# A change to a kernel

A Trainium2 kernel in Tile. Each change is traced through the code before it is run; then its result is given, and at the end why.

## The kernel

This version passes the check below. Parts that the changes do not touch are left out, as marked.

~~~python
import bisect
import heapq
import math
from contextlib import ExitStack
import numpy as np
import concourse.bass as bass
import concourse.tile as tile
from concourse import mybir
from concourse._compat import with_exitstack
from concourse.masks import make_identity
F32 = mybir.dt.float32
BF16 = mybir.dt.bfloat16
I32 = mybir.dt.int32
AF = mybir.ActivationFunctionType
ALU = mybir.AluOpType
AX = mybir.AxisListType
PSUM = bass.MemoryType.PSUM
P = 128
NB, T, D = 32, 128, 128
SIZES = (2, 2, 2, 4, 4, 4, 4, 4, 4, 2)
FIRST = tuple(sum(SIZES[:g]) for g in range(len(SIZES)))
NG = len(SIZES)
GB = max(SIZES)
assert sum(SIZES) == NB
H, DH = 16, 8
XH, XD = 16, 64
E, FF = 8, 512
NF = FF // P
# ... lines 29 to 31 left out
WINDOW = 64
COLS = {}
for _name, _n in (("mix_r", 1), ("mix_k", 1), ("mix_v", 1), ("mix_g", 1), ("mix_w", 1),
                  ("gn_w", 1), ("gn_b", 1), ("bq", 8), ("bk", 8),
                  ("bv", 8), ("gq", 1), ("lbq", 1), ("gk", 1), ("lbk", 1)):
    _at = sum(n for _, n in COLS.values())
# ... lines 38 to 50 stand in the diff
    def __init__(self, pool, tag, bufs, shape, name, dt=F32):
        self.pool, self.tag, self.bufs, self.shape, self.name, self.dt = pool, tag, bufs, shape, name, dt
        self.ap, self.left, self.held, self.follow = None, 0, False, []
    def __call__(self):
# ... lines 55 to 60 stand in the diff
    SWITCH, KEEP = 0.13, 0.0
    def __init__(self):
        self.ops, self.seen, self.at, self.size = [], {}, 0.0, 1.0
    def op(self, eng, weight, fn, r=(), w=(), land=0.0, at=None, mode=None):
        i = len(self.ops)
        deps, tiles = set(), []
        for keys, write in ((r, False), (w, True)):
            for key in keys:
                key, part = key if isinstance(key, tuple) and isinstance(key[0], (Ring, str)) else (key, None)
# ... lines 70 to 86 left out
        after = [[] for _ in range(n)]
# ... lines 88 to 93 left out
        engines = sorted({o[0] for o in self.ops})
        ready = {e: [] for e in engines}
        free_at = dict.fromkeys(engines, 0.0)
        room, events, order, t = {}, [], [], 0.0
        turns, modes = {}, dict.fromkeys(engines)
# ... lines 99 to 108 left out
        given = dict.fromkeys(turns, 0)
# ... lines 110 to 177 left out
def decoder_kernel(ctx: ExitStack, tc: tile.TileContext, a: dict, out: bass.AP):
    nc = tc.nc
    vec, act, pool, pe, sync = nc.vector, nc.scalar, nc.gpsimd, nc.tensor, nc.sync
    const = ctx.enter_context(tc.tile_pool(name="const", bufs=1))
    ps_big = ctx.enter_context(tc.tile_pool(name="ps_big", bufs=2, space=PSUM))
    ps_one = ctx.enter_context(tc.tile_pool(name="ps_one", bufs=4, space=PSUM))
    loads = []
    layer0 = ExitStack()
    const0 = layer0.enter_context(tc.tile_pool(name="const0", bufs=1))
    def load(name, shape, src, at=0.0, pool=const):
        t = pool.tile(shape, F32, tag=name, name=name)
        loads.append((at, name, t, src))
        return t
    x = []
    xv = a["x"].rearrange("b t d -> t b d")
    ov = out.rearrange("b t d -> t b d")
    for g in range(NG):
        xg = const.tile([P, SIZES[g], D], F32, tag=f"x{g}", name=f"x{g}")
# ... lines 196 to 210 stand in the diff
    wproj = load("wproj", [P, 2, D], a["woT"].rearrange("(c p) n -> p c n", p=P), at=3)
    fw = load("fw", [P, D], a["fw"], at=3)
    fdw = load("fdw", [P, 4], a["fdw"], at=3)
    def col(name, i=0):
        at, n = COLS[name]
        assert i < n
        return cols[:, at + i : at + i + 1]
    def row(name):
        at, n = ROWS[name]
        return rows[:, at : at + n]
    ident = const.tile([P, P], F32, tag="ident", name="ident")
# ... lines 222 to 239 left out
    vec.scalar_tensor_tensor(out=cenp, in0=hmp.unsqueeze(1).to_broadcast([P, DH, H]),
                             scalar=-1.0 / DH, in1=ident.rearrange("p (d h) -> p d h", h=H),
                             op0=ALU.mult, op1=ALU.add)
    center = const.tile([P, H, DH], F32, tag="center", name="center")
    vec.scalar_tensor_tensor(out=center, in0=hm.unsqueeze(2).to_broadcast([P, H, DH]),
                             scalar=-1.0 / DH, in1=ident.rearrange("p (h d) -> p h d", d=DH),
                             op0=ALU.mult, op1=ALU.add)
# ... lines 247 to 259 left out
    pool.iota(rank, pattern=[[-1, E]], base=E, channel_multiplier=0,
              allow_small_or_imprecise_dtypes=True)
    ut = const.tile([P, P], BF16, tag="ut", name="ut")
    pool.memset(ut, 1.0)
    pool.affine_select(out=ut, in_=ut, pattern=[[1, P]], compare_op=ALU.is_ge, fill=0.0,
                       base=-1, channel_multiplier=-1)
    ones16 = const.tile([P, P], BF16, tag="ones16", name="ones16")
    pool.memset(ones16, 1.0)
# ... lines 268 to 281 stand in the diff
    vec.memset(half[:, 1:2], 0.5 * math.exp(-0.5))
    gn2 = const.tile([P, 2], F32, tag="gn2", name="gn2")
    vec.tensor_scalar_mul(gn2[:, 0:1], col("gn_w"), 0.5)
    vec.tensor_scalar_mul(gn2[:, 1:2], col("gn_b"), 0.5)
    bq8 = const.tile([P, 8], F32, tag="bq8", name="bq8")
# ... lines 287 to 291 left out
    plan = None
    def V(weight, fn, r=(), w=()):
        plan.op("DVE", weight, fn, r, w)
    def A(weight, fn, r=(), w=()):
        plan.op("ACT", weight, fn, r, w)
    def G(weight, fn, r=(), w=(), land=0.0):
        plan.op("POOL", weight, fn, r, w, land)
    def M(weight, fn, r=(), w=(), mode=None):
        plan.op("PE", weight, fn, r, w, mode=mode)
    def S(weight, fn, r=(), w=(), land=3.0):
        plan.op("SP", weight, fn, r, w, land)
    def big(name):
        return Ring(ps_big, "big", 2, [P, 2, 512], name)
    def one(shape, name):
        return Ring(ps_one, "one", 4, shape, name)
    def xk(g):
        return f"x{g}"
    small, work = None, None
    def sm(shape, tag, name, bufs=3, dt=F32):
        return Ring(small, tag, bufs, shape, name, dt)
    def wt(shape, tag, name, bufs=2, dt=F32):
        return Ring(work, tag, bufs, shape, name, dt)
    def statistics(g, tag):
        mv = sm([P, SIZES[g], 2], f"{tag}_mv", f"{tag}_mv{g}", 2)
        ve, rstd, off = (sm([P, SIZES[g]], f"{tag}_{n}", f"{tag}_{n}{g}", 2) for n in ("ve", "rstd", "off"))
# ... lines 317 to 322 left out
        size, plan.size = plan.size, 1.0
        for i in range(SIZES[g]):
            V(0.45, moments(i), [(xk(g), i)], [(mv, i)])
        plan.size = size
        V(0.3, lambda: vec.tensor_scalar_add(ve(), mv()[:, :, 1], LN_EPS), [mv], [ve])
        G(1.0, lambda: pool.tensor_tensor(rstd(), ve(), mhalf[:, 0:SIZES[g]], ALU.pow), [ve], [rstd])
        V(0.3, lambda: vec.scalar_tensor_tensor(out=off(), in0=mv()[:, :, 0], scalar=-1.0, in1=rstd(),
                                                op0=ALU.mult, op1=ALU.mult), [mv, rstd], [off])
# ... lines 331 to 341 stand in the diff
        def fn():
            for i in range(SIZES[g]):
                act.activation(xn()[:, i], x[g][:, i], AF.Identity, scale=rstd()[:, i : i + 1],
                               bias=off()[:, i : i + 1])
        A(1.95, fn, [xk(g), rstd, off], [xn])
# ... lines 347 to 361 left out
        for _ in range(3):
            E(4 * weight, step, [var], [y, t])
    def turn4(g, src, view, name):
        ps = one([P, SIZES[g], T], name)
# ... lines 366 to 370 left out
    def turned(g, src, view, name, tag, bufs=2):
        ps = turn4(g, src, view, f"{name}p")
        t = wt([P, SIZES[g], T], tag, name, bufs)
        A(0.6, lambda: act.copy(t(), ps()), [ps], [t])
        return t
# ... lines 376 to 379 left out
    def add_bias(g, name):
        G(1.27, lambda: pool.tensor_add(x[g], x[g], row(name).unsqueeze(1).to_broadcast([P, SIZES[g], D])),
          ["rows"], [xk(g)])
    def project(g, src, w, name, keys=()):
        y_ps = one([P, SIZES[g], D], name)
        def fn():
            for b in range(SIZES[g]):
# ... lines 387 to 393 stand in the diff
    def rwkv(g):
        start, n = plan.at, SIZES[g]
        early = g < 3
        def w(i):
            return rw[:, i, :]
        def ring(tag, name=None, bufs=1, shape=(P, SIZES[g], T)):
            return wt(list(shape), tag, f"{name or tag}{g}", bufs)
        xn = normal(g, "rw")
        xp = ring("xp", shape=(P, SIZES[g], T + 1))
        ps = turn4(g, xn, same, f"rw_xnp{g}")
# ... lines 404 to 415 left out
        dd = ring("dd")
# ... lines 417 to 421 left out
        dx, la, lb = ring("dx"), ring("la"), ring("lb")
# ... lines 423 to 483 left out
        plan.at = start + 0.2 + SIZES[g] / 5
# ... lines 485 to 497 left out
        rstd = sm([P, SIZES[g], H], "gn_rstd", f"gn_rstd{g}", 1)
# ... lines 499 to 509 left out
    def load_ctxT(g, tag):
        t = wt([P, SIZES[g], T], "ctxT", f"{tag}_ctxT{g}")
        S(0.5, lambda: sync.dma_start(out=t(), in_=a["ctxT"][:, FIRST[g] * T : (FIRST[g] + SIZES[g]) * T]
                                      .rearrange("p (b t) -> p b t", t=T)), [], [t])
        return t
    def value_bias():
# ... lines 516 to 524 stand in the diff
            for c in range(8):
                pe.matmul(ps(), rep()[:, c], wo[:, c], start=(c == 0), stop=(c == 7))
        M(2.05, fn, [rep, "wo"], [ps])
        V(0.3, lambda: vec.tensor_add(row("wo_b"), row("wo_b"), ps()), [ps], ["rows"])
    def xattn0(g):
        start, n = plan.at, SIZES[g]
        plan.at = start - 0.95
        cT = load_ctxT(g, "xa")
        plan.at = start - 1.5
        xn = normal(g, "xa")
        xnT = turned(g, xn, same, f"xa_xnT{g}", "xa_xnT", 1)
# ... lines 536 to 588 left out
        plan.at = start + n / 4
        y_ps = one([P, n, D], f"xy{g}")
# ... lines 591 to 593 left out
        size, plan.size = plan.size, 1.0
        for b in range(n):
            M(1.85, lambda b=b: out_proj(b), [*outs, "wo"], [(y_ps, b)])
        plan.size = size
        residual(g, y_ps)
    def slot(g, c, b0, q, k, sums):
        m = f"{g}_{c}_{b0}"
        sc = big(f"sc{m}")
# ... lines 602 to 610 left out
        nm = sm([P, 2, 2], "nm", f"nm{m}")
        V(1.22, lambda: vec.tensor_reduce(nm(), sc().rearrange("p j (b k) -> p j b k", k=2 * T), AX.X,
                                          ALU.max, negate=True), [sc], [nm])
        e = wt([P, 2, 2, 2, T], "e", f"e{m}", 3)
        eT = wt([P, 2, 2, 2, T], "eT", f"eT{m}", 3)
        for par in range(2):
            def exps(par=par):
                for b in range(2):
# ... lines 619 to 625 stand in the diff
                    for b in range(2):
                        pe.transpose(tr()[:, half, b], e()[:, par, b, half], ident)
            M(0.44, turn, [(e, par)], [tr])
            if par:
                A(0.6, lambda tr=tr: act.copy(eT()[:, 1], tr()), [tr], [(eT, 1)])
# ... lines 631 to 653 stand in the diff
                pe.matmul(lg_ps()[:, b], xnT()[:, b], rwt, start=True, stop=True)
        M(0.95, logits, [xnT, "rwt"], [lg_ps])
        def st(shape, tag, dt=F32):
            return sm(shape, tag, f"{tag}{g}", 2, dt)
# ... lines 658 to 671 stand in the diff
                                                op0=ALU.mult, op1=ALU.add), [hot1, lg], [rest])
        m2, hot2 = first_max(rest, 2)
# ... lines 674 to 703 stand in the diff
                plan.at = base + 0.1 * (2 * b + i)
                def scatter(b=b, i=i):
                    at = slots[:, i, b0 + b : b0 + b + 1]
                    pool.tensor_copy(at, place[:, i, b0 + b : b0 + b + 1])
# ... lines 708 to 829 stand in the diff
    NVX = 3
# ... lines 831 to 837 stand in the diff
                                                  start=True, stop=True), [t], [ps2])
            V(0.2, lambda w=w, ps2=ps2: vec.tensor_copy(w, ps2()), [ps2], ["wqkv"])
    vxs = []
    def pad_values():
# ... lines 842 to 849 left out
        xnT = turned(g, normal(g, "sa"), same, f"sa_xnT{g}", "xnT")
# ... lines 851 to 853 left out
        size, plan.size = plan.size, 1.0
# ... lines 855 to 860 left out
        plan.size = size
# ... lines 862 to 865 left out
        E, eng, size = (V, vec, 0.6) if g < LEAD else (G, pool, 1.0)
# ... lines 867 to 892 left out
        xnT = turned(g, normal(g, "wa"), same, f"wa_xnT{g}", "xnT")
        add_bias(g, "b_proj")
        return xnT, cT, hqs, vx, vkey, band
    def attention(m, b, qT, kT, headmask, vx, vkey, mask, o):
        n = plan.at
        plan.at = n - 1.2
        km = wt([P, 4, T], "km", f"km{m}")
# ... lines 900 to 916 left out
        for half in range(2):
            def sc(half=half):
                return scs[half]().rearrange("p j (h k) -> p (j h) k", k=T)
            plan.at = n - 1.2
            nm = sm([P, 8], "nm16", f"nm16_{m}_{half}")
            e = wt([P, 8, T], "e16", f"e16_{m}_{half}", 4)
            V(1.22, lambda nm=nm, sc=sc: vec.tensor_reduce(nm(), sc(), AX.X, ALU.max, negate=True),
# ... lines 924 to 930 stand in the diff
                tr = one([P, 4, T], f"tr16_{m}_{half}_{j}")
                def turn(j=j, tr=tr, e=e):
                    for i in range(4):
                        pe.transpose(tr()[:, i], e()[:, 4 * j + i], ident)
                M(0.44, turn, [e], [tr])
# ... lines 936 to 942 left out
        plan.at = n
# ... lines 944 to 949 left out
        M(0.44, turn_back, [avs], [ot])
        rs = sm([P, H], "rs16", f"rs16_{m}")
        def normalise():
            oh = ot().rearrange("p i (j c) -> p (i j) c", c=VP)
            vec.reciprocal(rs(), oh[:, :, DH])
# ... lines 955 to 963 stand in the diff
            vec.tensor_scalar_max(amax(), amax(), 1e-30)
            vec.tensor_single_scalar(amax().bitcast(I32), amax().bitcast(I32), 0x7F800000, ALU.bitwise_and)
            factor(scale(), amax())
            vec.reciprocal(inv(), scale())
        V(1.3 + 1.0 * w, scales, [src], [amax, scale, inv])
        def inverse():
            pool.tensor_mul(t(), view(src()), bc(inv(), 32))
            pool.tensor_scalar(t(), t(), 6.0, -6.0, ALU.min, ALU.max)
        G(3.6 * w, inverse, [src, inv], [t])
        def steps():
            vec.tensor_single_scalar(c().bitcast(I32), t().bitcast(I32), 0x7F800000, ALU.bitwise_and)
            vec.tensor_scalar(c(), c(), 1.0, 4.0, ALU.max, ALU.min)
        V(0.2 + 1.3 * w, steps, [t], [c])
        def rounds():
            vec.scalar_tensor_tensor(out=t(), in0=c(), scalar=RND, in1=t(), op0=ALU.mult, op1=ALU.add)
            vec.scalar_tensor_tensor(out=t(), in0=c(), scalar=-RND, in1=t(), op0=ALU.mult, op1=ALU.add)
        V(0.3 + 2.0 * w, rounds, [c], [t])
        G(2.5 * w, lambda: pool.tensor_mul(t(), t(), bc(scale(), 32)), [scale], [t])
        return t
    fwt = {}
    def ffn_weights():
        for name, src, n in (("fw_f", fdw, 4), ("fa_f", row("d_act"), 1)):
            f = fwt[name] = const.tile([P, n], F32, tag=name, name=name)
# ... lines 987 to 997 stand in the diff
        V(0.2, lambda: vec.tensor_copy(fwt["T"], ps()), [ps], ["fwqT"])
    def ffn(g):
        xn = normal(g, "ff")
        add_bias(g, "f_b")
# ... lines 1002 to 1007 left out
    engines = {ET.PE, ET.DVE, ET.Activation, ET.Pool, ET.SP}
    plan = Plan()
    with tc.tile_pool(name="small0", bufs=1) as small, tc.tile_pool(name="work0", bufs=1) as work:
        for at, name, t, src in loads:
# ... lines 1012 to 1016 left out
        plan.at = -0.5
        value_bias()
        for g in range(NG):
            plan.at, plan.size = FIRST[g] / 4 - 1.7, SIZES[g] / 4
            rwkv(g)
            if g == 0:
                plan.at, plan.size = 0.3, 1.0
                clear()
            plan.at, plan.size = FIRST[g] / 4, SIZES[g] / 4
# ... lines 1026 to 1043 stand in the diff
            jobs += [("sa", g + 1)] * (g + 1 < NG) + [("wa", g)]
# ... lines 1045 to 1051 stand in the diff
            o = wt([P, SIZES[g], H, DH], "o16", f"{tag}_o{g}")
            plan.size = 1.0
            for b in range(SIZES[g]):
                plan.at = n
# ... lines 1056 to 1063 left out
        with tc.manual_schedule(engines=engines):
            plan.run()
def _layout(i):
# ... lines 1067 to 1069 left out
    rw = [f["L0_attn_ddlerp_w"].T] + [across(f[f"L0_attn_{n}_w"]).T for n in "kgw"]
    rw += [across(f["L0_attn_out_w"].T), f["L0_attn_r_w"].T, f["L0_attn_v_w"].T]
    c = {f"mix_{m}": f[f"L0_attn_mix_{m}"] for m in "rkvgw"}
    c |= {"gn_w": across(f["L0_attn_gn_weight"]), "gn_b": across(f["L0_attn_gn_bias"]),
# ... lines 1074 to 1080 stand in the diff
        "ctx": f["ctx_1024"],
        "ctxT": f["ctx_1024"].reshape(NB * T, D).T,
# ... lines 1083 to 1088 stand in the diff
        "mkT": f["L0_xattn_mk"][0].T,
        "mv": f["L0_xattn_mv"][0],
        "wo": f["L0_xattn_wo_w"],
        "routerT": f["L0_ffn_router_w"].T,
# ... lines 1093 to 1116 left out
~~~

## The check

Each version is built for the chip and then run in the instruction-level simulator with its race detector on. The run must end, and the outputs must be finite and agree with the reference within bounds. A version can fail by a data race, a semaphore race, a deadlock, NaN or inf, wrong values, a read of memory that it has not written, or a refusal by the build. The simulator fills memory that was never written with NaN and refuses most reads of bytes that still belong to an earlier tile. Tile gives a tile its slot at its first write; tiles of one tag take their slots in the order in which the code first writes them, while other ready work may be reordered; a deadlock over slots is found when the kernel is built. The race detector takes semaphore waits and drains, with what follows from them, as order. Queue order serves between TensorE's matmuls and transposes, except in the row-tile case below; on another engine it does not order a compute instruction's write after an earlier compute instruction's read, whatever the distance. It also counts as data races, when nothing orders them, two engines on one PSUM bank and 32-partition quadrant, reads included; two matmuls from different row tiles of one tiling mode into one bank and quadrant; and two Pool instructions in which different Q7 cores both read or both write the same 16 partitions, the cores being counted from each operand's start partition. A wait on an engine's compute instruction covers its earlier compute instructions. Most reads of SBUF or PSUM bytes last written under another tensor's name are refused, padding included.

## Change 1, to the kernel above

~~~diff
--- before.py
+++ after.py
@@ -38,13 +38,16 @@
     COLS[_name] = (_at, _n)
 NCOL = sum(n for _, n in COLS.values())
 ROWS = {}
-for _name, _n in (("bv", XH * XD), ("wo_b", D), ("bo", D), ("b_proj", D), ("f_b", D), ("d_act", 1)):
+for _name, _n in (("wo_b", D), ("bo", D), ("b_proj", D), ("f_b", D), ("d_act", 1)):
     _at = sum(n for _, n in ROWS.values())
     ROWS[_name] = (_at, _n)
 NROW = sum(n for _, n in ROWS.values())
 CAP = NB * T
 BLK = 2 * P
 NBLK = (2 * CAP + E * (BLK - 1)) // BLK
+BLK1 = (2 * FIRST[-1] * T - E * (BLK - 1)) // BLK
+LEVELS = CAP // BLK
+ROW = D + 4
 RW_DD, RW_K, RW_G, RW_W, RW_OUT, RW_R, RW_V = range(7)
 NRW = 7
 class Ring:
@@ -55,6 +58,8 @@
         if self.ap is None:
             self.ap = self.pool.tile(self.shape, self.dt, tag=self.tag, bufs=self.bufs, name=self.name)
         return self.ap
+class Given:
+    space = None
 class Plan:
     HANDOVER = {("PE", "ACT"): 0.2, ("PE", "DVE"): 0.2, ("DVE", "PE"): 0.13, ("DVE", "ACT"): 0.17,
                 ("DVE", "POOL"): 0.2, ("ACT", "DVE"): 0.07, ("ACT", "POOL"): 0.15, ("POOL", "DVE"): 0.05}
@@ -196,15 +201,15 @@
         x.append(xg)
     for g in range(NG):
         loads.append((FIRST[g] / 4 - 1.9, f"x{g}", x[g], xv[:, FIRST[g] : FIRST[g] + SIZES[g], :]))
-    rw = load("rw", [P, NRW, D], a["rw"], at=-1.89, pool=const0)
+    rw = load("rw", [P, NRW, D], a["rw"], at=-1.89)
     cols = const.tile([P, NCOL], F32, tag="cols", name="cols")
     sync.dma_start(out=cols, in_=a["cols"])
-    wk = load("wk", [P, XH * XD], a["wk"], at=-1.0, pool=const0)
-    wv = load("wv", [P, XH * XD], a["wv"], at=-0.97, pool=const0)
-    wq = load("wq", [P, XH * XD], a["wq"], at=-0.98, pool=const0)
+    wk = load("wk", [P, XH * XD], a["wk"], at=-1.0)
+    wv = load("wv", [P, XH * XD], a["wv"], at=-0.97)
+    wq = load("wq", [P, XH * XD], a["wq"], at=-0.98)
     rows = load("rows", [P, NROW], a["rows"].partition_broadcast(P), at=-0.96)
-    mkT = load("mkT", [P, 8, T], a["mkT"].rearrange("(c p) m -> p c m", p=P), at=-0.95, pool=const0)
-    mvx = load("mvx", [P, XH, XD], a["mv"].rearrange("p (h d) -> p h d", d=XD), at=-0.94, pool=const0)
+    mkT = load("mkT", [P, 8, T], a["mkT"].rearrange("(c p) m -> p c m", p=P), at=-0.95)
+    mvx = load("mvx", [P, XH, XD], a["mv"].rearrange("p (h d) -> p h d", d=XD), at=-0.94)
     wo = load("wo", [P, 8, D], a["wo"].rearrange("(c p) n -> p c n", p=P), at=-0.93, pool=const0)
     rwt = load("rwt", [P, E], a["routerT"], at=0.9, pool=const0)
     wqkv = load("wqkv", [P, 3 * D], a["wqkvT"], at=3)
@@ -268,14 +273,28 @@
     region = const.tile([P, 1, E], F32, tag="region", name="region")
     pool.iota(region, pattern=[[CAP, E]], base=0, channel_multiplier=0,
               allow_small_or_imprecise_dtypes=True)
-    blkno = const.tile([1, NBLK, 1], F32, tag="blkno", name="blkno")
-    pool.iota(blkno, pattern=[[1, NBLK]], base=0, channel_multiplier=0,
+    level = const0.tile([P, LEVELS + 1, E], F32, tag="level", name="level")
+    pool.iota(level, pattern=[[1, LEVELS + 1], [0, E]], base=-1, channel_multiplier=0,
+              allow_small_or_imprecise_dtypes=True)
+    expert = const0.tile([P, LEVELS + 1, E], F32, tag="expert", name="expert")
+    pool.iota(expert, pattern=[[0, LEVELS + 1], [1, E]], base=0, channel_multiplier=0,
+              allow_small_or_imprecise_dtypes=True)
+    begins = const0.tile([P, LEVELS + 1, E], F32, tag="begins", name="begins")
+    pool.iota(begins, pattern=[[BLK, LEVELS + 1], [CAP, E]], base=-BLK - E * CAP, channel_multiplier=0,
+              allow_small_or_imprecise_dtypes=True)
+    ones = const0.tile([P, (LEVELS + 1) * E], F32, tag="ones", name="ones")
+    pool.memset(ones, 1.0)
+    turn_no = const0.tile([P, 1], F32, tag="turn_no", name="turn_no")
+    pool.iota(turn_no, pattern=[[0, 1]], base=1, channel_multiplier=1,
+              allow_small_or_imprecise_dtypes=True)
+    token = const0.tile([P, NB], F32, tag="token", name="token")
+    pool.iota(token, pattern=[[T, NB]], base=1, channel_multiplier=1,
               allow_small_or_imprecise_dtypes=True)
     dram = ctx.enter_context(tc.tile_pool(name="dram", bufs=1, space=bass.MemoryType.DRAM))
-    xreg = dram.tile([E * CAP, D], F32, tag="xreg", name="xreg")
-    yblk = dram.tile([NBLK * BLK, D], F32, tag="yblk", name="yblk")
+    xreg = dram.tile([E * CAP + BLK, ROW], F32, tag="xreg", name="xreg")
+    ytok = dram.tile([1 + 2 * NB * T, D], F32, tag="ytok", name="ytok")
     spill = {n: dram.tile([P, GB * T], F32, tag=f"spill_{n}", name=f"spill_{n}") for n in "vr"}
-    zero = const0.tile([P, 512], F32, tag="zero", name="zero")
+    zero = const.tile([P, 4 * ROW], F32, tag="zero", name="zero")
     pool.memset(zero, 0.0)
     half = const.tile([P, 2], F32, tag="half", name="half")
     vec.memset(half[:, 0:1], 0.5)
@@ -331,11 +350,11 @@
         return rstd, off
     def normal(g, tag, bufs=1):
         rstd, off = statistics(g, tag)
-        xn = wt([P, SIZES[g], D], f"{tag}_xn", f"{tag}_xn{g}", bufs)
+        xn = wt([P, SIZES[g], ROW if tag == "moe" else D], f"{tag}_xn", f"{tag}_xn{g}", bufs)
         if tag in ("rw", "xa", "moe"):
             def scale():
                 for i in range(SIZES[g]):
-                    pool.tensor_scalar(xn()[:, i], x[g][:, i], rstd()[:, i : i + 1], off()[:, i : i + 1],
+                    pool.tensor_scalar(xn()[:, i, 0:D], x[g][:, i], rstd()[:, i : i + 1], off()[:, i : i + 1],
                                        ALU.mult, ALU.add)
             G(2.0, scale, [xk(g), rstd, off], [xn])
             return xn
@@ -387,7 +406,7 @@
                 pe.matmul(y_ps()[:, b], src()[:, b], w, start=True, stop=True)
         M(1.0, fn, [src, *keys], [y_ps])
         residual(g, y_ps)
-    sel = const0.tile([P, DH, DH, H], F32, tag="sel", name="sel")
+    sel = const.tile([P, DH, DH, H], F32, tag="sel", name="sel")
     for j in range(DH):
         pool.tensor_copy(sel[:, j], ident.rearrange("p (h j) -> p j h", j=DH)[:, j].unsqueeze(1)
                          .to_broadcast([P, DH, H]))
@@ -516,9 +535,10 @@
         ps = one([P, D], "bv_ps")
         bk = cols[:, COLS["bk"][0] : COLS["bk"][0] + 8]
         V(1.2, lambda: vec.tensor_sub(mkT, mkT, bc(bk, T)), [], ["mkT"])
-        rep = wt([P, 8, T], "e", "bv_rep", 3)
+        bvr, rep = wt([P, XH * XD], "e", "bv_row", 3), wt([P, 8, T], "e", "bv_rep", 3)
+        S(1.3, lambda: sync.dma_start(out=bvr(), in_=a["bvrow"].partition_broadcast(P)), [], [bvr], 2.2)
         V(1.2, lambda: vec.tensor_sub(mvx.rearrange("p h d -> p (h d)"), mvx.rearrange("p h d -> p (h d)"),
-                                      row("bv")), ["rows"], ["mvx"])
+                                      bvr()), [bvr], ["mvx"])
         at = COLS["bv"][0]
         G(2.0, lambda: pool.tensor_copy(rep(), bc(cols[:, at : at + 8], T)), [], [rep])
         def fn():
@@ -619,7 +639,7 @@
                     act.activation(e()[:, par, b], sc()[:, par, b * 2 * T : (b + 1) * 2 * T]
                                    .rearrange("p (c k) -> p c k", k=T), AF.Exp, bias=nm()[:, par, b : b + 1],
                                    accum_out=sums()[:, b0 + b, par : par + 1])
-            A(1.37, exps, [sc, nm], [(e, par), (sums, (par, b0))])
+            A(1.37, exps, [sc, nm], [(e, par), (sums, (par, b0)), ("exp", (m, par))])
             tr = one([P, 2, 2, T], f"tr{m}_{par}")
             def turn(par=par, tr=tr):
                 for half in range(2):
@@ -631,23 +651,28 @@
             else:
                 V(0.68, lambda tr=tr: vec.tensor_copy(eT()[:, 0], tr()), [tr], [(eT, 0)])
         return eT
-    wgt = const.tile([P, NB, 2], F32, tag="wgt", name="wgt")
     slots = const.tile([P, 2, NB], I32, tag="slots", name="slots")
     place = const.tile([P, 2, NB], F32, tag="place", name="place")
-    hots = const.tile([P, 2, NB, E], F32, tag="hots", name="hots")
+    code = const.tile([P, NBLK], F32, tag="code", name="code")
+    tab = const.tile([1, 2, NBLK], I32, tag="tab", name="tab")
     taken = const.tile([P, NB + 1, E], BF16, tag="taken", name="taken")
     pool.memset(taken[:, 0], 0.0)
     def clear():
         for e in range(E):
             S(5.0, lambda e=e: sync.dma_start(
                 out=xreg[e * CAP : (e + 1) * CAP, :].rearrange("(p r) d -> p (r d)", p=P)
-                .rearrange("p (a n) -> p a n", n=512),
-                in_=zero.unsqueeze(1).to_broadcast([P, CAP * D // P // 512, 512])), [("scan", (1 + e // 4, 2 * (e % 4)))], [("xzero", e)], 3.0)
+                .rearrange("p (a n) -> p a n", n=4 * ROW),
+                in_=zero.unsqueeze(1).to_broadcast([P, CAP // P // 4, 4 * ROW])),
+              [("scan", (1 + e // 4, 2 * (e % 4)))], [("xzero", e)], 3.0)
+        S(0.5, lambda: sync.dma_start(
+            out=xreg[E * CAP :, :].rearrange("(p r) d -> p (r d)", p=P), in_=zero[:, 0 : BLK // P * ROW]),
+          [("scan", (2, 7))], [("xzero", E)], 3.0)
     scattered = []
     def route(g):
         b0 = FIRST[g]
         xn = normal(g, "moe")
-        xnT = turned(g, xn, same, f"moe_xnT{g}", "moe_xnT", 1)
+        xnT = turned(g, xn, lambda t: t[:, :, 0:D], f"moe_xnT{g}", "moe_xnT", 1)
+        G(0.12, lambda: pool.tensor_copy(xn()[:, :, D + 3], token[:, b0 : b0 + SIZES[g]]), [], [(xn, 3)])
         lg_ps = one([P, SIZES[g], E], f"lg_ps{g}")
         def logits():
             for b in range(SIZES[g]):
@@ -658,14 +683,16 @@
         lg, rest = st([P, SIZES[g], E], "lg"), st([P, SIZES[g], E], "rest")
         V(0.2, lambda: vec.tensor_copy(lg(), lg_ps()), [lg_ps], [lg])
         def first_max(src, i):
-            m, km, hot = st([P, SIZES[g]], f"m{i}"), st([P, SIZES[g]], f"km{i}"), st([P, SIZES[g], E], f"hot{i}")
+            m, hot = st([P, SIZES[g]], f"m{i}"), st([P, SIZES[g], E], f"hot{i}")
+            def km():
+                return xn()[:, :, D + 2]
             def fn():
                 vec.tensor_reduce(m(), src(), AX.X, ALU.max)
                 vec.tensor_tensor(hot(), src(), bc(m(), E), ALU.is_equal)
                 vec.tensor_mul(hot(), hot(), rank.to_broadcast([P, SIZES[g], E]))
                 vec.tensor_reduce(km(), hot(), AX.X, ALU.max)
                 vec.tensor_tensor(hot(), hot(), bc(km(), E), ALU.is_equal)
-            V(0.9, fn, [src], [m, km, hot])
+            V(0.9, fn, [src], [m, (xn, 2), hot])
             return m, hot
         m1, hot1 = first_max(lg, 1)
         V(0.2, lambda: vec.scalar_tensor_tensor(out=rest(), in0=hot1(), scalar=-3e38, in1=lg(),
@@ -674,30 +701,28 @@
         th = st([P, SIZES[g]], "th")
         V(0.2, lambda: vec.tensor_sub(th(), m1(), m2()), [m1, m2], [th])
         A(0.25, lambda: act.activation(th(), th(), AF.Tanh, scale=0.5), [], [th])
-        wa, wb = wgt[:, b0 : b0 + SIZES[g], 0], wgt[:, b0 : b0 + SIZES[g], 1]
         def weights():
-            vec.tensor_scalar(wa, th(), 0.5, 0.5, ALU.mult, ALU.add)
-            vec.tensor_scalar(wb, th(), -0.5, 0.5, ALU.mult, ALU.add)
-        V(0.4, weights, [th], [("wgt", g)])
+            vec.tensor_scalar(xn()[:, :, D], th(), 0.5, 0.5, ALU.mult, ALU.add)
+            vec.tensor_scalar_mul(xn()[:, :, D + 1], th(), -1.0)
+        V(0.4, weights, [th], [(xn, 0)])
         both = st([P, SIZES[g], E], "both", BF16)
         def count():
             vec.tensor_add(both(), hot1(), hot2())
             for b in range(SIZES[g]):
                 vec.tensor_add(taken[:, b0 + b + 1], taken[:, b0 + b], both()[:, b])
-        V(0.8, count, [hot1, hot2], ["taken", both])
+        V(0.8, count, [hot1, hot2] + [f"taken{g - 1}"] * (g > 0), [f"taken{g}", both])
         pl_ps = one([P, SIZES[g], E], f"pl_ps{g}")
         def places():
             pe.matmul(pl_ps(), ut, both(), start=True, stop=False)
             pe.matmul(pl_ps(), ones16, taken[:, b0 : b0 + SIZES[g]], start=False, stop=True)
-        M(0.3, places, [both, "taken"], [pl_ps])
+        M(0.3, places, [both, f"taken{g}"], [pl_ps])
         pl = st([P, SIZES[g], E], "pl")
         V(0.2, lambda: vec.tensor_add(pl(), pl_ps(), region.to_broadcast([P, SIZES[g], E])), [pl_ps], [pl])
         for i, hot in enumerate((hot1, hot2)):
             def find(i=i, hot=hot):
-                vec.tensor_copy(hots[:, i, b0 : b0 + SIZES[g]], hot())
                 vec.tensor_mul(hot(), hot(), pl())
                 vec.tensor_reduce(place[:, i, b0 : b0 + SIZES[g]], hot(), AX.X, ALU.add)
-            V(0.6, find, [pl], [hot, ("hots", (g, i)), ("place", (g, i))])
+            V(0.4, find, [pl], [hot, ("place", (g, i))])
         base = plan.at
         for b in range(SIZES[g]):
             for i in range(2):
@@ -708,122 +733,185 @@
                     d = pool.indirect_dma_start(
                         out=xreg, out_offset=bass.IndirectOffsetOnAxis(ap=at, axis=0),
                         in_=xn()[:, b], in_offset=None)
-                    tc.declare_no_dep(d.ins, group="scatter", reason="rows of their own")
+                    for group in ("scatter", "fetches"):
+                        tc.declare_no_dep(d.ins, group=group, reason="rows of their own")
                     tc.add_to_no_dep_group("scatter", d.ins)
-                    scattered.append(d.ins)
+                    scattered.append((g, d.ins))
                 plan.size = 1.0
                 G(1.25, scatter, [xn, ("place", (g, i)), "xzero"], [("xreg", (g, b, i)), ("slots", (g, b, i))], 2.5)
-    def block_table():
-        n_ps = one([P, E], "n_ps")
-        M(0.2, lambda: pe.matmul(n_ps(), ones16, taken[:, NB], start=True, stop=True), ["taken"], [n_ps])
-        tab = const.tile([1, 2, NBLK], I32, tag="tab", name="tab")
+    def wait_for(d, instructions):
+        for i in instructions:
+            tc.add_manual_dep(d.ins, i.name, mybir.DependencyInfo(
+                mybir.DependencyClass.Sync, mybir.DependencyReason.DATA), reason="all its rows are there")
+    state = {}
+    def block_table(second):
+        n = FIRST[-1] if not second else NB
+        line = [P, LEVELS + 1, E]
+        key = f"tab{int(second)}"
+        n_ps = one([P, E], f"{key}_n")
+        M(0.2, lambda: pe.matmul(n_ps(), ones16, taken[:, n], start=True, stop=True), [f"taken{NG - 1 if second else NG - 2}"], [n_ps])
         def st(shape, tag, dt=F32):
-            return const.tile(shape, dt, tag=tag, name=tag)
-        end = st([P, 1, E + 1], "end")
-        def blocks():
-            nb_i = st([P, E], "nb_i", I32)
-            vec.tensor_scalar_add(nb_i, n_ps(), BLK - 1.0)
-            vec.tensor_single_scalar(nb_i, nb_i, BLK.bit_length() - 1, ALU.arith_shift_right)
-            vec.memset(end[:, :, 0:1], 0.0)
-            vec.tensor_copy(end[:, 0, 1:], nb_i)
-            for e in range(1, E):
-                vec.tensor_add(end[:, :, e + 1 : e + 2], end[:, :, e + 1 : e + 2], end[:, :, e : e + 1])
-            ends = end[0:1, :, 1:].to_broadcast([1, NBLK, E])
-            past = st([1, NBLK, E], "past")
-            vec.tensor_tensor(past, blkno.to_broadcast([1, NBLK, E]), ends, ALU.is_ge)
-            ex = st([1, NBLK], "ex")
-            vec.tensor_reduce(ex, past, AX.X, ALU.add)
-            vec.tensor_scalar_min(ex, ex, E - 1.0)
-            vec.tensor_mul(past, past, ends)
-            first = st([1, NBLK], "first")
-            vec.tensor_reduce(first, past, AX.X, ALU.max)
-            vec.tensor_sub(first, blkno[:, :, 0], first)
-            vec.tensor_scalar_mul(first, first, float(BLK))
-            vec.scalar_tensor_tensor(out=first, in0=ex, scalar=float(CAP), in1=first, op0=ALU.mult, op1=ALU.add)
-            vec.tensor_scalar_mul(ex, ex, float(P))
-            vec.tensor_copy(tab[:, 0], first)
-            vec.tensor_copy(tab[:, 1], ex)
-        V(4.5, blocks, [n_ps], ["tab", "end"])
-        def results():
-            move = st([P, 1, E], "move")
-            vec.tensor_scalar_mul(move, end[:, :, 0:E], float(BLK))
-            vec.tensor_sub(move, move, region)
-            hv = hots.rearrange("p i b e -> p (i b) e")
-            vec.tensor_mul(hv, hv, move.to_broadcast([P, 2 * NB, E]))
-            by = st([P, 2 * NB], "by")
-            vec.tensor_reduce(by, hv, AX.X, ALU.add)
-            vec.tensor_add(by, by, place.rearrange("p i b -> p (i b)"))
-            vec.tensor_copy(slots.rearrange("p i b -> p (i b)"), by)
-        V(2.5, results, ["end", "hots", "place"], ["slots", "hots"])
-        return tab
-    def expert_block(j, tab):
+            return const0.tile(shape, dt, tag=f"{key}_{tag}", name=f"{key}_{tag}")
+        def blocks_of(name, more):
+            t, f = st([P, E], f"{name}i", I32), st([P, 1, E], name)
+            vec.tensor_scalar_add(t, n_ps(), more)
+            vec.tensor_single_scalar(t, t, BLK.bit_length() - 1, ALU.arith_shift_right)
+            vec.tensor_copy(f[:, 0], t)
+            return f
+        valid, count, hit = (sm(line, f"tab_{t}", f"{key}_{t}", 1) for t in ("valid", "count", "hit"))
+        col = st([P, 3], "col")
+        def find():
+            lv = level[:, 1:]
+            if not second:
+                state["full"] = full = blocks_of("full", 0.0)
+                state["taken"] = st([P, LEVELS, E], "taken")
+                vec.memset(valid()[:, 0:1], 0.0)
+                vec.tensor_tensor(valid()[:, 1:], lv, full.to_broadcast([P, LEVELS, E]), ALU.is_lt)
+            else:
+                full, some = state["full"], blocks_of("some", BLK - 1.0)
+                v, w = valid()[:, 1:], hit()[:, 1:]
+                vec.tensor_tensor(valid()[:, 0:1], some, full, ALU.is_gt)
+                vec.tensor_tensor(v, lv, some.to_broadcast([P, LEVELS, E]), ALU.is_lt)
+                vec.tensor_sub(v, v, state["taken"])
+                vec.tensor_tensor(w, lv, full.to_broadcast([P, LEVELS, E]), ALU.is_equal)
+                vec.tensor_mul(w, w, valid()[:, 0:1].to_broadcast([P, LEVELS, E]))
+                vec.tensor_sub(v, v, w)
+                vec.scalar_tensor_tensor(out=begins[:, 0:1], in0=full, scalar=float(BLK), in1=begins[:, 1:2],
+                                         op0=ALU.mult, op1=ALU.add)
+            vec.tensor_tensor_scan(count().rearrange("p k e -> p (k e)"), ones,
+                                   valid().rearrange("p k e -> p (k e)"), 0.0, ALU.mult, ALU.add)
+            if not second:
+                vec.scalar_tensor_tensor(out=state["taken"], in0=count()[:, 1:], scalar=float(BLK1), in1=valid()[:, 1:],
+                                         op0=ALU.is_le, op1=ALU.mult)
+            vec.scalar_tensor_tensor(out=hit(), in0=count(), scalar=turn_no[:, 0:1], in1=valid(),
+                                     op0=ALU.is_equal, op1=ALU.mult)
+            for i, of in enumerate((begins, expert)):
+                vec.tensor_mul(count(), hit(), of)
+                vec.tensor_reduce(col[:, i : i + 1], count(), AX.XY, ALU.add)
+            vec.tensor_scalar_add(col[:, 0:1], col[:, 0:1], float(E * CAP))
+            vec.tensor_scalar(col[:, 2:3], col[:, 1:2], -1.0, float(E), ALU.mult, ALU.add)
+            vec.tensor_scalar_mul(col[:, 1:2], col[:, 1:2], float(P))
+        V(5.5, find, [n_ps, f"{key}_first"], [valid, count, hit, f"{key}_col"])
+        wide = wt([P, 3, P], "raw", f"{key}_wide", 2)
+        V(0.6, lambda: [vec.tensor_scalar_mul(wide()[:, i], ident, col[:, i : i + 1]) for i in range(3)],
+          [f"{key}_col"], [wide])
+        ps = one([P, 3, P], f"{key}_ps")
+        M(0.7, lambda: pe.matmul(ps().rearrange("p i n -> p (i n)"), ones[:, 0:P], wide().rearrange("p i n -> p (i n)"),
+                                 start=True, stop=True), [wide], [ps])
+        j0, n = (BLK1, NBLK - BLK1) if second else (0, BLK1)
+        def keep():
+            vec.tensor_copy(tab[:, :, j0 : j0 + n], ps()[0:1, 0:2, 0:n])
+            vec.tensor_copy(code[:, j0 : j0 + n], ps()[:, 2, 0:n])
+        V(0.5, keep, [ps], [key])
+    given = Given()
+    def turns(tag, tiles, j):
+        r = Ring(given, tag, len(tiles), None, f"{tag}{j}")
+        r.ap = tiles[j % len(tiles)]
+        return r
+    def parts(t, n, width):
+        return [t[:, i * 2 * width : (i + 1) * 2 * width].rearrange("p (c d) -> p c d", d=width) for i in range(n)]
+    w_tiles = [wk, wq, wv, mkT.rearrange("p c m -> p (c m)"), mvx.rearrange("p h d -> p (h d)")]
+    w_keys = ["wk", "wq", "wv", "mkT", "mvx"]
+    b_tiles = [const.tile([P, NF + D], F32, tag=f"wb{i}", name=f"wb{i}") for i in range(5)]
+    xr_tiles = parts(sel.rearrange("p j k h -> p (j k h)"), 3, ROW) + parts(zero, 2, ROW)
+    yr_tiles = parts(rw.rearrange("p i n -> p (i n)"), 3, D)
+    results = []
+    BLK_AT = [0.04]
+    def expert_block(j, first):
         def wished(blocks):
-            plan.at = (j + blocks) / NBLK - 3
-        wished(-3)
-        wts = wt([P, 2 * FF + NF + D], "wts", f"wts{j}", 6)
-        xr = wt([P, 2, D], "xr", f"xr{j}", 6)
-        def fetch():
-            row0 = sync.value_load(tab[0:1, 0, j : j + 1], min_val=0, max_val=E * CAP - BLK)
-            wrow = sync.value_load(tab[0:1, 1, j : j + 1], min_val=0, max_val=(E - 1) * P)
-            sync.dma_start(out=wts(), in_=a["wexp"][bass.ds(wrow, P), :])
-            d = sync.dma_start(out=xr(), in_=xreg[bass.ds(row0, BLK), :].rearrange("(c p) d -> p c d", p=P))
-            if j == 0:
-                for s in scattered:
-                    tc.add_manual_dep(d.ins, s.name, mybir.DependencyInfo(
-                        mybir.DependencyClass.Sync, mybir.DependencyReason.DATA), reason="all rows are there")
-        S(1.2, fetch, ["tab", "xreg"], [wts, xr], 4.0)
+            plan.at = first + (j + blocks) * BLK_AT[0]
+        wished(-4)
+        w, wb, xr = turns("wts", w_tiles, j), turns("wb", b_tiles, j), turns("xr", xr_tiles, j)
+        key = f"tab{int(j >= BLK1)}"
+        def fetch_weights():
+            row = sync.value_load(tab[0:1, 1, j : j + 1], min_val=0, max_val=(E - 1) * P)
+            sync.dma_start(out=w(), in_=a["wexp"][bass.ds(row, P), 0 : 2 * FF])
+            sync.dma_start(out=wb(), in_=a["wexp"][bass.ds(row, P), 2 * FF :])
+        S(1.2, fetch_weights, [key], [w, wb] + w_keys[j : j + 1], 4.0)
+        def fetch_rows():
+            row = sync.value_load(tab[0:1, 0, j : j + 1], min_val=0, max_val=E * CAP)
+            d = sync.dma_start(out=xr(), in_=xreg[bass.ds(row, BLK), :].rearrange("(c p) d -> p c d", p=P))
+            there = [i for g, i in scattered if g < NG - 1 or j >= BLK1]
+            if j < BLK1:
+                tc.declare_no_dep(d.ins, group="scatter", keep=there, reason="rows of other blocks")
+                tc.add_to_no_dep_group("fetches", d.ins)
+            if j in (0, BLK1):
+                wait_for(d, there)
+        S(1.0, fetch_rows, [key] + [("xreg", (g, b, i)) for g in range(NG - 1 if j < BLK1 else NG)
+                                    for b in range(SIZES[g]) for i in range(2)], [xr], 3.5)
+        wished(-0.6)
         tr = one([P, 2, P], f"xr_ps{j}")
         def turn():
             for c in range(2):
-                pe.transpose(tr()[:, c], xr()[:, c], ident)
-        wished(-0.6)
+                pe.transpose(tr()[:, c], xr()[:, c, 0:D], ident)
         M(0.24, turn, [xr], [tr])
-        xT = wt([P, 2, P], "xT", f"xT{j}")
+        xT = tiles_of("xT", j, [P, 2, P])
         V(0.42, lambda: vec.tensor_copy(xT(), tr()), [tr], [xT])
-        hT = wt([P, NF, BLK], "eT16", f"hT{j}", 4)
+        which, to, wgt, at = (sm([P, 2], f"bk_{n}", f"bk_{n}{j}", 3, dt) for n, dt in
+                              (("which", F32), ("to", F32), ("wgt", F32), ("at", I32)))
+        def whose():
+            vec.tensor_scalar(which(), xr()[:, :, D + 2], code[:, j : j + 1], None, ALU.is_equal)
+            vec.scalar_tensor_tensor(out=to(), in0=which(), scalar=float(NB * T), in1=xr()[:, :, D + 3],
+                                     op0=ALU.mult, op1=ALU.add)
+            vec.tensor_mul(wgt(), which(), xr()[:, :, D + 1])
+            vec.tensor_add(wgt(), wgt(), xr()[:, :, D])
+        V(0.7, whose, [xr, key], [which, to, wgt])
+        hT = tiles_of("hT", j, [P, NF, BLK])
         h_ps = big(f"h_ps{j}")
         def hid(f):
             return h_ps()[:, f % 2, f // 2 * BLK : (f // 2 + 1) * BLK]
         y_ps = one([P, 2, D], f"moe_y{j}")
         for f in range(NF):
             wished((0.0, 0.1, 0.5, 0.6)[f])
-            M(0.44, lambda f=f: pe.matmul(hid(f), wts()[:, f * P : (f + 1) * P],
+            M(0.44, lambda f=f: pe.matmul(hid(f), w()[:, f * P : (f + 1) * P],
                                          xT().rearrange("p c t -> p (c t)"), start=True, stop=True),
-              [wts, xT], [(h_ps, f % 2)])
-            A(0.47, lambda f=f: act.activation(hT()[:, f], hid(f), AF.Gelu,
-                                               bias=wts()[:, 2 * FF + f : 2 * FF + f + 1]),
-              [(h_ps, f % 2), wts], [(hT, f)])
+              [w, xT], [(h_ps, f % 2)])
+            A(0.47, lambda f=f: act.activation(hT()[:, f], hid(f), AF.Gelu, bias=wb()[:, f : f + 1]),
+              [(h_ps, f % 2), wb] + ["exp"] * (j < BLK1), [(hT, f), ("gelu", (j, f))])
         for c in range(2):
             def second(c=c):
                 for f in range(NF):
                     pe.matmul(y_ps()[:, c], hT()[:, f, c * P : (c + 1) * P],
-                              wts()[:, FF + f * P : FF + (f + 1) * P], start=(f == 0), stop=(f == NF - 1))
+                              w()[:, FF + f * P : FF + (f + 1) * P], start=(f == 0), stop=(f == NF - 1))
             wished(1.3 + 0.5 * c)
-            M(0.93, second, [hT, wts], [(y_ps, c)])
-        yr = wt([P, 2, D], "yr", f"yr{j}", 4)
-        V(0.42, lambda: vec.tensor_add(yr(), y_ps(), wts()[:, 2 * FF + NF :].unsqueeze(1).to_broadcast([P, 2, D])),
-          [y_ps, wts], [yr])
-        S(0.5, lambda: sync.dma_start(out=yblk[j * BLK : (j + 1) * BLK, :].rearrange("(c p) d -> p c d", p=P),
-                                      in_=yr()), [yr], [("yblk", j)])
+            M(0.93, second, [hT, w], [(y_ps, c)])
+        yr = turns("yr", yr_tiles, j)
+        def result():
+            vec.tensor_add(yr(), y_ps(), wb()[:, NF:].unsqueeze(1).to_broadcast([P, 2, D]))
+            for c in range(2):
+                vec.tensor_scalar_mul(yr()[:, c], yr()[:, c], wgt()[:, c : c + 1])
+        V(0.9, result, [y_ps, wb, wgt], [yr] + ["rw"] * (j < 3))
+        for c in range(2):
+            def scatter(c=c):
+                pool.tensor_copy(at()[:, c : c + 1], to()[:, c : c + 1])
+                d = pool.indirect_dma_start(
+                    out=ytok, out_offset=bass.IndirectOffsetOnAxis(ap=at()[:, c : c + 1], axis=0),
+                    in_=yr()[:, c], in_offset=None)
+                for group in ("results", "loads"):
+                    tc.declare_no_dep(d.ins, group=group, reason="places of their own")
+                tc.add_to_no_dep_group("results", d.ins)
+                results.append((j, d.ins))
+            G(1.25, scatter, [yr, to], [("ytok", (j, c)), (at, c)], 2.5)
     def combine(g):
-        plan.size = 1.0
-        for b in range(SIZES[g]):
+        blocks = BLK1 + E if FIRST[g] + SIZES[g] <= 4 else NBLK
+        plan.size = SIZES[g] / 4
+        y2 = wt([P, 2, SIZES[g], D], "y2", f"y2_{g}", 2)
+        def fetch():
+            need = [i for j, i in results if j < blocks]
             for i in range(2):
-                at = FIRST[g] + b
-                yg = wt([P, D], "yg", f"yg{at}_{i}", 8)
-                G(1.0, lambda i=i, at=at, yg=yg: pool.indirect_dma_start(
-                    out=yg(), out_offset=None, in_=yblk,
-                    in_offset=bass.IndirectOffsetOnAxis(ap=slots[:, i, at : at + 1], axis=0)),
-                  ["slots", "yblk"], [yg], 2.5)
-                if g < LEAD:
-                    V(0.36, lambda i=i, at=at, yg=yg, b=b: vec.scalar_tensor_tensor(
-                        out=x[g][:, b], in0=yg(), scalar=wgt[:, at, i : i + 1], in1=x[g][:, b],
-                        op0=ALU.mult, op1=ALU.add), [yg], [(xk(g), b)])
-                    continue
-                def weigh(i=i, at=at, yg=yg, b=b):
-                    pool.tensor_scalar(yg(), yg(), wgt[:, at, i : i + 1], None, ALU.mult)
-                    pool.tensor_add(x[g][:, b], x[g][:, b], yg())
-                G(0.6, weigh, [], [yg, (xk(g), b)])
+                row = 1 + i * NB * T + FIRST[g] * T
+                d = sync.dma_start(out=y2()[:, i], in_=ytok[row : row + SIZES[g] * T, :]
+                                   .rearrange("(b t) d -> t b d", t=T))
+                if blocks < NBLK:
+                    tc.declare_no_dep(d.ins, group="results", keep=need, reason="other tokens' places")
+                    tc.add_to_no_dep_group("loads", d.ins)
+                wait_for(d, need)
+        S(0.8, fetch, [("ytok", (j, c)) for j in range(BLK1, blocks) for c in range(2)], [y2], 3.0)
+        for i in range(2):
+            if g < LEAD:
+                V(0.69, lambda i=i: vec.tensor_add(x[g], x[g], y2()[:, i]), [y2], [xk(g)])
+            else:
+                G(1.3, lambda i=i: pool.tensor_add(x[g], x[g], y2()[:, i]), [y2], [xk(g)])
     LEAD = 2
     RG = 4
     VP = 32
@@ -831,7 +919,7 @@
     def centre_qk():
         for i in range(2):
             w = wqkv[:, i * D : (i + 1) * D]
-            ps, t, ps2 = one([P, P], f"wc_t{i}"), wt([P, P], "wc", f"wc{i}"), one([P, P], f"wc_m{i}")
+            ps, t, ps2 = one([P, P], f"wc_t{i}"), wt([P, P], "la", f"wc{i}", 1), one([P, P], f"wc_m{i}")
             M(0.2, lambda w=w, ps=ps: pe.transpose(ps(), w, ident), ["wqkv"], [ps])
             V(0.2, lambda ps=ps, t=t: vec.tensor_copy(t(), ps()), [ps], [t])
             M(0.3, lambda t=t, ps2=ps2: pe.matmul(ps2(), t(), center.rearrange("p h d -> p (h d)"),
@@ -924,7 +1012,7 @@
               [scs[half]], [nm])
             V(1.22, lambda nm=nm, sc=sc, e=e: vec.tensor_add(e(), sc(), bc(nm(), T)), [scs[half], nm], [e])
             plan.at = n - 0.5
-            A(1.06, lambda e=e: act.activation(e(), e(), AF.Exp), [], [e])
+            A(1.06, lambda e=e: act.activation(e(), e(), AF.Exp), ["gelu"], [e])
             eT = wt([P, 8, T], "eT16", f"eT16_{m}_{half}", 4)
             eTs.append(eT)
             for j in range(2):
@@ -955,9 +1043,9 @@
             vec.tensor_mul(o()[:, b], oh[:, :, 0:DH], bc(rs(), DH))
         V(0.55, normalise, [ot], [rs, (o, b)])
     RND = 0.5 * 1.5 * 2.0**23
-    def quantise(src, view, nblk, factor, tag, n):
+    def quantise(src, view, nblk, factor, tag, n, tags=None):
         amax, scale, inv = (sm([P, nblk], f"{tag}_{k}", f"{tag}_{k}{n}", 2) for k in ("amax", "scale", "inv"))
-        t, c = (wt([P, nblk, 32], f"{tag}_{k}", f"{tag}_{k}{n}", 1) for k in "tc")
+        t, c = (wt([P, nblk, 32], tags[k] if tags else f"{tag}_{k}", f"{tag}_{k}{n}", 1) for k in "tc")
         w = nblk / 32
         def scales():
             vec.tensor_reduce(amax(), view(src()), AX.X, ALU.max, apply_absolute_value=True)
@@ -987,11 +1075,12 @@
             def factor(f=f, src=src):
                 act.activation(f, src, AF.Tanh, scale=4.0)
                 act.activation(f, f, AF.Exp, scale=0.5 * math.log(2.0))
-            A(0.6, factor, [], [name])
+            A(0.6, factor, ["rows", "fdw"], [name, ("exp", name)])
             V(0.2, lambda f=f: vec.tensor_scalar_mul(f, f, 0.25), [], [name])
-        src = wt([P, 4, 32], "fw_src", "fw_src", 1)
-        V(0.2, lambda: vec.tensor_copy(src().rearrange("p n k -> p (n k)"), fw), ["fw_f"], [src])
-        w_q = quantise(src, same, 4, lambda o, i: vec.tensor_mul(o, i, fwt["fw_f"]), "fwq", "")
+        src = wt([P, 4, 32], "dx", "fw_src", 1)
+        V(0.2, lambda: vec.tensor_copy(src().rearrange("p n k -> p (n k)"), fw), ["fw_f", "fw"], [src])
+        w_q = quantise(src, same, 4, lambda o, i: vec.tensor_mul(o, i, fwt["fw_f"]), "fwq", "",
+                       {"t": "lb", "c": "dd"})
         ps = one([P, P], "fwq_ps")
         M(0.2, lambda: pe.transpose(ps(), w_q().rearrange("p n k -> p (n k)"), ident), [w_q], [ps])
         fwt["T"] = const.tile([P, P], F32, tag="fwqT", name="fwqT")
@@ -1026,18 +1115,28 @@
             xattn0(g)
             plan.at, plan.size = (FIRST[g] + SIZES[g]) / 4 + 0.1, SIZES[g] / 4
             route(g)
-        plan.at, plan.size = NB / 4 + 0.2, 1.0
-        tab = block_table()
+        plan.at, plan.size = FIRST[-1] / 4 + 0.1, 1.0
+        centre_qk()
+        ffn_weights()
+        plan.at = FIRST[-1] / 4 + 0.25
+        block_table(False)
+        plan.at = NB / 4 + 0.2
+        block_table(True)
+        def tiles_of(name, j, shape):
+            return wt(shape, ("la", "lb")[j % 2], f"xT{j}", 1) if name == "xT" else wt(shape, "eT", f"hT{j}", 3)
+        for j in range(BLK1):
+            expert_block(j, NB / 4 + 0.15)
         with tc.manual_schedule(engines=engines):
             plan.run()
     layer0.close()
     plan = Plan()
     with tc.tile_pool(name="small1", bufs=1) as small, tc.tile_pool(name="work1", bufs=1) as work:
-        for j in range(NBLK):
-            expert_block(j, tab)
-        plan.at = -1
-        ffn_weights()
-        centre_qk()
+        def tiles_of(name, j, shape):
+            return wt(shape, "xT", f"xT{j}") if name == "xT" else wt(shape, "eT16", f"hT{j}", 4)
+        BLK_AT[0] = 0.5
+        for j in range(BLK1, NBLK):
+            expert_block(j, -NBLK * BLK_AT[0] - 8)
+        plan.at = -12
         pad_values()
         jobs = [("sa", 0)]
         for g in range(NG):
@@ -1045,7 +1144,7 @@
         n = 0
         for i, (tag, g) in enumerate(jobs):
             if tag == "sa":
-                plan.at = n - 8
+                plan.at = n - 12 if g < LEAD else n - 8
                 combine(g)
             plan.at, plan.size = n - 4, SIZES[g] / 4
             got = (prepare_sa if tag == "sa" else prepare_wa)(g, i)
@@ -1074,7 +1173,7 @@
           "bq": f["L0_xattn_wq_b"], "bk": f["L0_xattn_wk_b"],
           "bv": f["L0_xattn_wv_b"], "gq": np.tile(f["L1_attn_gq"], H), "lbq": np.tile(f["L1_attn_bq"], H),
           "gk": np.tile(f["L1_attn_gk"], H), "lbk": np.tile(f["L1_attn_bk"], H)}
-    r = {"bv": f["L0_xattn_wv_b"], "wo_b": f["L0_xattn_wo_b"], "bo": f["L1_attn_bo"],
+    r = {"wo_b": f["L0_xattn_wo_b"], "bo": f["L1_attn_bo"],
          "b_proj": f["L1_xattn_b_proj"], "f_b": f["L1_ffn_bias"], "d_act": f["L1_ffn_delta_act"]}
     got = {
         "x": f["x"],
@@ -1083,6 +1182,7 @@
         "rw": np.stack(rw, axis=1),
         "cols": np.concatenate([c[n].reshape(-1, P).T for n in COLS], axis=1),
         "rows": np.concatenate([r[n].reshape(-1) for n in ROWS]),
+        "bvrow": f["L0_xattn_wv_b"],
         "wq": f["L0_xattn_wq_w"],
         "wk": f["L0_xattn_wk_w"],
         "wv": f["L0_xattn_wv_w"],
~~~

### Trace

1. The hunks in order.
 - ROWS loses "bv". BLK1, LEVELS, ROW and class Given are new.
 - rw, wk, wv, wq, mkT, mvx, zero and sel move from const0 to const.
 - New const0 tables: level, expert, begins, ones, turn_no, token. xreg becomes [E*CAP+BLK, ROW]; ytok replaces yblk.
 - `normal` gives "moe" 132 columns. value_bias reads a new `bvr` in tag "e".
 - Softmax exps get "exp" keys. clear also zeroes the spare block.
 - route writes four extra columns and scatters them. block_table is rewritten and called twice.
 - expert_block uses const tiles in rotation, 22 blocks running in the first plan, and scatters to ytok. combine loads from ytok.
 - centre_qk and ffn_weights move to the first plan, in tags la, lb, dx, dd.

2. Constants. LEVELS = 4096/256 = 16. NBLK = (8192+2040)//256 = 39. FIRST[-1] = 30, so BLK1 = (7680-2040)//256 = 22. With eight remainders of at most 255 each, the full blocks after 30 batches hold at least 5640 rows, hence at least 22 blocks. All first-plan blocks are therefore full and hold only rows of groups 0 to 8.

3. Do the views fit? A 2*132 piece is 264 columns. sel has 8*8*16 = 1024 and three pieces need 792; zero has 528, exactly two. rw has 896 and three pieces of 256 need 768. The five weight tiles have 1024 each, equal to 2*FF. b_tiles have 132 = NF + D. xreg's clear writes 32*132 = 4224 columns per partition, 8 times 528; the spare block writes 264. All agree.

4. Are the table values right? For k >= 1, begins is 256(k-1) + 4096e - 32768, and the closing addition of 32768 restores the row. With no hit the row is 32768, the zeroed spare block, and `max_val=E * CAP` plus 256 is the exact end of xreg. turn_no is p+1; the scan with ones counts valid entries; hit picks number p+1. In the second call k = 0 is the partial block at level `full`, `begins[:, 0:1]` is set to full*256 + 4096e - 32768, and the same entry is subtracted from v at `lv == full`. Taken blocks are subtracted too. None is listed twice.

5. The row broadcast. `wide` is the identity scaled by col, and ones[:, 0:P] (136 columns, so 128 exist) transposed times it puts col[n] in every partition. ps is 3*128*4 = 1536 bytes, inside one 2 KiB bank, as the Trainium skill's PSUM page requires of a matmul output. keep copies columns 0..21, then 0..16 to 22..38. In int32 and fp32, multiples of 256 up to 32768 are exact.

6. Are the routing columns right? km is E - e, and the second first_max overwrites D+2, leaving the second expert's code. code is E - expert, so which = 1 exactly in the second expert's block. D is 0.5+0.5t and D+1 is -t, so the weight becomes 0.5-0.5t there. Destination is 4096*which + token + 1, and combine loads from 1 + i*4096 + FIRST*128. These match. scatter reads `[xn]`, covering parts 0, 2 and 3, so columns 128 to 131 are all written first.

7. Empty rows: D+2 is 0, code lies in 1..8, so which is 0 and the destination is row 0 with weight 0. Blocks 22..38 have 17*256 = 4352 places for 2560 pairs, leaving 1792 writes to row 0. Are these a race? They lie in DMAs declared free of each other with "places of their own", which is untrue of row 0. The Trainium skill's DMA page says repeated indices keep one writer's data and that nothing orders DMAs across the 16 engines. Row 0 is never loaded, since loads start at row 1, so values are unharmed. Whether the detector counts indirect destinations by index is not shown; this stays open as a risk.

8. Scatters of group 9 beside fetches j < 22: by step 2 these address other rows. `wait_for(d, there)` at j = 0 covers groups 0 to 8, and later fetches on the same queue are issued after that wait. At j = 22 all groups are waited for. A scatter issued after a fetch declares both groups, so no edge is drawn back. It closes.

9. Early combine. Groups 0 and 1 cover batches 0..3, so at most 512 rows per expert, levels 0 and 1. At most 16 such blocks exist; full ones come among the first 22 in level order, the rest are k = 0 entries, which are the next at most eight. `blocks = BLK1 + E` = 30 covers them, and wait_for lists their scatters, recorded because the first plan has run with blocks 0 to 21 and the fetch op reads the ytok keys of blocks 22 to 29. Other groups wait for all 39.

10. wk, wq, wv, mkT, mvx and rw get write keys for their first turn. zero's clear is ordered through xzero to xreg. sel has no key: could fetch j = 0 be planned before a read by rwkv? Its wish is 8.15 - 0.16 = 7.99, that of the last group, rwkv(9), is 5.8, and it needs tab0 and scatters of group 8, whose route wish is 7.6. The sel readers and plan lines are left out; the printed priorities put them earlier. Tile orders the bytes either way.

11. Slots. wc0, wc1 and even xT share la with one buffer; odd xT shares lb after fwq's t. Each holder's readers (matmul, transpose, first products) are free of the later holder, so the chain runs. hT fits "eT" with 1024 columns and 3 buffers. bvr and bv_rep fit "e"; bvr is loaded before the subtraction. "raw" is declared in unseen lines; its size only grows to the maximum.

12. Space. Second plan: const gains about 20 KiB for five tiles, 3.5 + 4 + 2 + 2.6 KiB more; work1 loses 6*4624 bytes of wts, 6 KiB xr, 4 KiB yr and 4 KiB yg, and gains 8 KiB y2. It about balances. First plan: rows lose 4 KiB and hots 2 KiB, against b_tiles 2.6 KiB, tables about 2.3 KiB and small temporaries of a few KiB. Growth is small; the total cannot be formed.

13. Operand legality: Pool touches SBUF only (`at`, `to`, `x`, `y2`); n_ps, ps and y_ps are read by VectorE, one PSUM input each. The gelu "exp" keys are declared before the experts, so no cycle appears between exps and gelus.

14. Weighing. No step gives a certain fault. The riskiest new accesses are the row-0 scatters, harmless in value but possibly flagged, and the keyless sel reuse, closed by priorities. The fetches beside group 9's scatters are closed by the BLK1 bound. The forecast is a pass, a data race being the main alternative.

Verdict before the run: it passes the check (chance of passing: 62 in 100).

### Result

The version failed with a data race.

~~~text
RaceCondition: Single-core race (core 0)
WRITE(ytok_154) without proper synchronization with prior op WRITE(ytok_154) that updates DMASW6_49 to 208, but this WRITE only waited on DMASW6_49 >= 192. Both are SDMA packets (numbered per (queue, engine) ring, over the whole run, in the order their producers registered them): prior is packets on SWDGE queue 0 (qPoolDynamic) engines 0,1,2,3,4,5,6,7,8,9,10,11,12,13,14,15 (#102 on engine 0); current is packets on SWDGE queue 0 (qPoolDynamic) engines 0,1,2,3,4,5,6,7,8,9,10,11,12,13,14,15 (#103 on engine 0): the two DMAs spray these bytes over their engines differently (or the simulator does no [cut]
Prior Instruction I-12152 :  PL DMACopy wait:S[Pool_49]>=504 out=[dt.float32@ytok_154_set:[[128, 8193], [1, 128]]] in=[dt.float32@rw_77_set+256:[[896, 128], [1, 128]], dt.int32@bk_at19_12148_set:[[2, 128], [1, 1]], R[Pool_last_index_12150]] queue=qPoolDynamic mode=Copy oob_is_err=True cce_op=AluOpType.bypass single_packet=False ant_dge_precooked=False  update:S[DMASW6_49]+=16
Current Instruction I-12166 :  PL DMACopy wait:S[Pool_49]>=505 out=[dt.float32@ytok_154_set:[[128, 8193], [1, 128]]] in=[dt.float32@rw_77_set+384:[[896, 128], [1, 128]], dt.int32@bk_at19_12148_set+1:[[2, 128], [1, 1]], R[Pool_last_index_12164]] queue=qPoolDynamic mode=Copy oob_is_err=True cce_op=AluOpType.bypass single_packet=False ant_dge_precooked=False  update:S[DMASW7_49]+=16
~~~

## Trying a fix

Block 19's two scatters (`bk_at19`, halves 0 and 1) both write `ytok_154`: the first brings DMASW6_49 to 208, the second waited only for 192. The explanation of the packets is cut. A full block has distinct destinations, so shared row 0 is the likely clash. In `block_table` the matmul's lambda reads `n` when the plan runs, after `j0, n = ...` has rebound it. The first table thus counts 22 batches, 5632 pairs, which guarantee only 15 full blocks instead of 23; unfilled turns fetch zero rows. The second counts 17 batches. Binding `n=n` mends both. Correct counts still leave empty places in blocks 22 to 38, as step 7 says. Ordering scatters would leave duplicates inside one DMA, so the patch gives each empty place its own unread row.

~~~diff
--- before.py
+++ after.py
@@ -293,5 +293,8 @@
     dram = ctx.enter_context(tc.tile_pool(name="dram", bufs=1, space=bass.MemoryType.DRAM))
     xreg = dram.tile([E * CAP + BLK, ROW], F32, tag="xreg", name="xreg")
-    ytok = dram.tile([1 + 2 * NB * T, D], F32, tag="ytok", name="ytok")
+    ytok = dram.tile([1 + 2 * NB * T + (NBLK - BLK1) * BLK, D], F32, tag="ytok", name="ytok")
+    spare_row = const.tile([P, 2], F32, tag="spare_row", name="spare_row")
+    pool.iota(spare_row, pattern=[[P, 2]], base=1 + 2 * NB * T, channel_multiplier=1,
+              allow_small_or_imprecise_dtypes=True)
     spill = {n: dram.tile([P, GB * T], F32, tag=f"spill_{n}", name=f"spill_{n}") for n in "vr"}
     zero = const.tile([P, 4 * ROW], F32, tag="zero", name="zero")
@@ -750,5 +753,5 @@
         key = f"tab{int(second)}"
         n_ps = one([P, E], f"{key}_n")
-        M(0.2, lambda: pe.matmul(n_ps(), ones16, taken[:, n], start=True, stop=True), [f"taken{NG - 1 if second else NG - 2}"], [n_ps])
+        M(0.2, lambda n=n: pe.matmul(n_ps(), ones16, taken[:, n], start=True, stop=True), [f"taken{NG - 1 if second else NG - 2}"], [n_ps])
         def st(shape, tag, dt=F32):
             return const0.tile(shape, dt, tag=f"{key}_{tag}", name=f"{key}_{tag}")
@@ -854,4 +857,9 @@
             vec.scalar_tensor_tensor(out=to(), in0=which(), scalar=float(NB * T), in1=xr()[:, :, D + 3],
                                      op0=ALU.mult, op1=ALU.add)
+            if j >= BLK1:
+                vec.tensor_scalar(wgt(), xr()[:, :, D + 3], 0.0, None, ALU.is_equal)
+                vec.scalar_tensor_tensor(out=wgt(), in0=spare_row, scalar=float((j - BLK1) * BLK), in1=wgt(),
+                                         op0=ALU.add, op1=ALU.mult)
+                vec.tensor_add(to(), to(), wgt())
             vec.tensor_mul(wgt(), which(), xr()[:, :, D + 1])
             vec.tensor_add(wgt(), wgt(), xr()[:, :, D])
~~~

With counts of 30 and 32 batches, the first 22 blocks are full and their destinations distinct. Later empty places go to rows 8193 to 12544, one per block, half and partition; `combine` stops at row 8192. The price is 8 bytes per partition before padding, 4352 DRAM rows and three small VectorE instructions in each of 17 blocks. The second plan was perhaps never reached, so a hidden fault in its tile reuse or loads is the main risk. Chance of passing: 70 in 100.

The patched version passed the check.

The pass confirms that binding `n` and giving empty places rows of their own together remove the race and keep the values right; the patched version was not run on a chip. The patch cures both faults, adds no order between scatters and keeps all that the change set out to do, for a larger `ytok`. Neither repair was run alone. The padding rows apply only from block 22 on, so the binding alone mends the race of block 19; the need for separate padding rows rests on reading.

## Why change 1 failed

A closure reads the value that a name has when it runs. Before the change `block_table` read `taken[:, NB]`, which nothing rebinds, and each block wrote its own rows of `yblk`, padding included. The Trainium skill's DMA page says that one queue does not order a DMA's write after an earlier DMA's write. Row 0 is never loaded, so that collision alone harms nothing. The wrong counts would harm a chip: at most 5632 + 8*256 = 7680 of 8192 pairs get scattered.

The trace in hindsight. Steps 2 and 4 went wrong. Step 2's bound of 22 full blocks holds for 30 batches, and step 4 passed the table values without asking which `n` the lambda sees. Step 5 even used the later values, 22 and 17, from the line that rebinds it. Deferred execution was visible: other lambdas bind names with defaults such as `lambda w=w, ps2=ps2:`, and `plan.run()` comes last. Step 8 therefore cannot rest on step 2, though its conclusion holds: an empty block fetches the spare block and a listed one holds only rows of the first 22 batches. In step 9, waiting for all 39 blocks no longer covers every row that the other groups load.

Step 7 found the kind of collision, different DMAs writing row 0 under "places of their own", but placed it only in blocks 22 to 38 and left it open. Its 1792 padding rows span several blocks, each with two scatters that nothing orders, so even with the intended counts it pointed to a race. The check counts a data race as a failure and makes no exception for an unread row. Step 14 then ranked this below a pass, and the BLK1 bound on which it closed the fetches falls with step 2.

To carry over. When closures run later, check every captured name for a rebinding before they run, be it further down the function or by a loop's next turn. When scatters are declared independent, check that those which no wait orders share no destination, padding rows included, even if nobody reads them.
